# A change to a kernel

A Trainium2 kernel in raw Bass. Each change is traced through the code before it is run; then its result is given, and at the end why.

## The inputs

From the reference program:

~~~python
kernel_name = 'mk_gps_d1_gnn_r8_0d0820'
~~~

The reference program's inputs, by name, type and shape:

~~~text
x: float32 [1250, 512]
src: int32 [40000]
dst: int32 [40000]
L0_gnn_W1: float32 [512, 1024]
L0_gnn_b1: float32 [1024]
L0_gnn_W2: float32 [1024, 512]
L0_gnn_b2: float32 [512]
L0_gnn_eps: float32 [1]
L0_mix_W_qkv: float32 [1536, 512]
L0_mix_W_out: float32 [512, 512]
L0_mix_b_out: float32 [512]
L0_ffn_router_w: float32 [16, 512]
L0_ffn_router_b: float32 [16]
L0_ffn_w1: float32 [16, 256, 512]
L0_ffn_b1: float32 [16, 256]
L0_ffn_w2: float32 [16, 512, 256]
L0_ffn_b2: float32 [16, 512]
~~~

## The kernel

This version passes the check below. Parts that the changes do not touch are left out, as marked.

~~~python
from contextlib import ExitStack
import concourse.bass as bass
from concourse import mybir
P = 128
N = 1250
D = 512
NT = 10
LAST = N - (NT - 1) * P
KD = D // P
HEADS, DH = 8, 64
PAIRS = HEADS // 2
BLOCKS = [(0, 418), (418, 416), (834, 416)]
BW = 418
FC_TILES = [range(0, 3), range(3, 6), range(6, 8), range(8, 10)]
LN_GROUPS = NT // 2
NEEDS = [-(-(o + n) // P) for o, n in BLOCKS]
HID = 1024
KH = HID // P
EDGES = 40000
CE = 125
CP = 80
CJ = 4
NC = CP * CJ
WD = 32
NW = NT * P // WD
WPG = P // WD
WCOL = NT * WD
RING = 8
WBUF = 4
OHW = P + WCOL
USUAL = [-(-EDGES * min(WD, N - w * WD) // (N * CE)) + 1 for w in range(NW)]
FIRST = [sum(USUAL[:w]) for w in range(NW + 1)]
EXP = 16
DFF = 256
KF = DFF // P
EW = KD * DFF + KF * D
MAXT = 2 * N // P + EXP + 5
EPS = 1e-5
SCALE = DH ** -0.5
CAP = NT * P
XS_ROWS = EXP * CAP + 6 * P
FILLS = [range(i * (XS_ROWS // P) // HEADS * P, (i + 1) * (XS_ROWS // P) // HEADS * P) for i in range(HEADS)]
FAR_DOWN = -3.0e38
WHOLE = 12582912.0
FAR = 1000.0
def layer(nc, x, src, dst, wqkv, wo, bo, gw1, gb1, gw2, gb2, geps, rw, rb, ew, eb1, eb2, out):
    f32r = mybir.dt.float32r
    f32, f16, bf16, i32 = mybir.dt.float32, mybir.dt.float16, mybir.dt.bfloat16, mybir.dt.int32
    ALU = mybir.AluOpType
    ACT = mybir.ActivationFunctionType
    X = mybir.AxisListType.X
    xn_rows = nc.dram_tensor("xn_rows", [NT * P, D], f32, kind="Internal").ap()
    base_rows = nc.dram_tensor("base_rows", [NT * P, D], f32, kind="Internal").ap()
    xs = nc.dram_tensor("slots", [XS_ROWS, D], f32, kind="Internal").ap()
    with ExitStack() as ctx:
        def sb(name, shape, dt=f32):
            return ctx.enter_context(nc.sbuf_tensor(name, shape, dt))
        def sem(name):
            return ctx.enter_context(nc.semaphore(name))
        SLAB = 198848
        SLAB_AT = -(-nc.sbuf_base // 32) * 32
        arena = sb("arena", [P, SLAB // 4])
        def at(a, shape, parts=P):
            n = 1
            for s in shape:
                n *= s
            v = arena[0:parts, a // 4:a // 4 + n]
            if len(shape) == 2:
                v = v.rearrange("p (a b) -> p a b", b=shape[1])
            if len(shape) == 3:
                v = v.rearrange("p (a b c) -> p a b c", b=shape[1], c=shape[2])
            return v
        def split_tensor(name, a, shape):
            return nc.alloc_sbuf_tensor_at(name, [P] + shape, f32r, offset=SLAB_AT + a, align_bytes=8)
        A_T, RINGB, VALB = 0, 10240, 24576
        XN, RSTT, SET0 = 27216, 47696, 68176
        SETB = 3 * 4 * N + 120
        TMPK = SET0 + SETB
        SET1 = 88416
        NPB = 2
        RSTB = RINGB + 7680
        SPAREB = RSTB + 4 * D
        QT, KT, VT = 117408, 137408, 157888
        XR = VT + 4 * NT * D
        K32, Q32, VAT = SET0, VT, SET1 + 8192
        PROBS = SET0 + 4 * PAIRS * N
        xn = at(XN, [NT, D])
# ... lines 88 to 98 left out
        NCP = NC + max(USUAL)
# ... lines 100 to 120 left out
        HB = 3 * P
# ... lines 122 to 124 left out
        xr = at(VT + NT * D * 4, [NT, D])
        x2n_t = at(VT + NT * D * 4 - 4096, [2, KD, P])
        x2n = at(XN, [NT, D])
        E_BASE = 16384 // 4
        def expert_at(e):
            return E_BASE + (EXP - 1 - e) * EW
        S = 4 * (E_BASE + EXP * EW)
# ... lines 132 to 136 left out
        def small(k, *shape):
            return at(640 * k, list(shape))
        logits, prob, tmp, oh1, oh2, rank, gates = (small(k, NT, EXP) for k in range(7))
# ... lines 140 to 146 left out
        gates_t = at(S + 14336, [NT * P], parts=EXP)
        w1_now = at(S + 19456, [2, KD * DFF])
        ident = sb("ident", [P, P])
# ... lines 150 to 152 left out
        bias_b2, bias_bo = sb("bias_b2", [P, D]), sb("bias_bo", [P, D])
# ... lines 154 to 176 left out
        b2_sb = sb("b2_sb", [EXP, D])
# ... lines 178 to 191 left out
        bank = [ctx.enter_context(nc.psum_tensor(f"bank{i}", [P, 512], f32)) for i in range(8)]
        AV, AW, NB = 4, (5, 7), 6
        x_in = [sem(f"x_in{i}") for i in range(LN_GROUPS)]
        edges_in, bias_in, b1_in, rw_in, rb_in, b2_in, eps_in = (
            sem(s) for s in ("edges_in", "bias_in", "b1_in", "rw_in", "rb_in", "b2_in", "eps_in"))
        wk_in, wq_in, wv_in, w1_in, w2_in, wo_in, eb1_in = (sem(s) for s in ("wk_in", "wq_in", "wv_in", "w1_in", "w2_in", "wo_in", "eb1_in"))
        ew_in = [sem(f"ew_in{e}") for e in range(EXP)]
        zero_filled = sem("zero_filled")
        xpad_ready, zeros_ready, pool_chain, consts_ready = (
            sem(s) for s in ("xpad_ready", "zeros_ready", "pool_chain", "consts_ready"))
        base_ready = sem("base_ready")
        dve_chain, var_ready, std_ready, xn_ready = (sem(s) for s in ("dve_chain", "var_ready", "std_ready", "xn_ready"))
        xnt_ps, xnt_saved = sem("xnt_ps"), sem("xnt_saved")
        proj_ps, proj_saved = sem("proj_ps"), sem("proj_saved")
        edge_ready, edge_ps, edge_saved, min_ps = (sem(s) for s in ("edge_ready", "edge_ps", "edge_saved", "min_ps"))
        marks_ready, mins_ps, mincol_ready, bounds_ready = (
            sem(s) for s in ("marks_ready", "mins_ps", "mincol_ready", "bounds_ready"))
        onehots_ready, onehots_used = sem("onehots_ready"), sem("onehots_used")
        spare_ready, spare_used, spare_in = sem("spare_ready"), sem("spare_used"), sem("spare_in")
        xn_stored, base_stored, base_in, xn_hi_ready, xn_lo_ready = (
            sem(n) for n in ("xn_stored", "base_stored", "base_in", "xn_hi_ready", "xn_lo_ready"))
        spare_chain, spare_waited = sem("spare_chain"), sem("spare_waited")
        chunks_ready, cols_ready = sem("chunks_ready"), sem("cols_ready")
        window_saved = sem("window_saved")
        neigh_ps, rst_ready, rstt_ps, rstt_saved = (sem(s) for s in ("neigh_ps", "rst_ready", "rstt_ps", "rstt_saved"))
# ... lines 217 to 223 left out
        mix_ps, x2_ready = sem("mix_ps"), sem("x2_ready")
# ... lines 225 to 228 left out
        gates_ready, gt_ps, gt_saved, gb_ps, gb_added = (
            sem(s) for s in ("gates_ready", "gt_ps", "gt_saved", "gb_ps", "gb_added"))
        scattered, w_ready = sem("scattered"), sem("w_ready")
        xg_in = [sem(f"xg_in{i}") for i in range(2)]
# ... lines 233 to 242 left out
        def rows(t):
            return LAST if t == NT - 1 else P
# ... lines 245 to 248 left out
        NPROJ = len(projections)
        steps = [(p, b, t) for p in range(PAIRS) for b in range(len(BLOCKS)) for t in range(NT)]
        NS = len(steps)
        NM = PAIRS * len(BLOCKS)
        NPRE = NPROJ + NT
        HIGH_FROM = 8
        PREP, FROM, EARLY = 4, 8, 8
        EVERY = 3.35
        pe_after, act_after, dve_after = ([[] for _ in range(NPRE + NS)] for _ in range(3))
        def start(w):
            return FROM + w * (NPRE - FROM) / EARLY if w < EARLY else NPRE + (w - EARLY) * EVERY
        summed = []
        def used(made):
            return made + (2 if made >= NPRE - 1 else 1)
# ... lines 263 to 284 left out
        @block.sync
        def _(sp):
            xv = x[0:(NT - 1) * P, :].rearrange("(t p) d -> p t d", p=P)
            def tiles_of_x(i):
                sp.dma_start(xr[:, 2 * i:min(2 * i + 2, NT - 1), :],
                             xv[:, 2 * i:min(2 * i + 2, NT - 1), :]).then_inc(x_in[i], 16)
            def columns_of_w(i, landed):
                sp.dma_start(w_qkv[:, (i + 1) % 3, :, :], wqkv[:, :, i * D:(i + 1) * D]).then_inc(landed, 16)
            tiles_of_x(0)
            tiles_of_x(1)
            tiles_of_x(2)
            columns_of_w(1, wk_in)
            tiles_of_x(3)
            columns_of_w(0, wq_in)
            tiles_of_x(4)
            sp.wait_ge(xpad_ready, 1)
            sp.dma_start(xr[0:LAST, NT - 1, :], x[(NT - 1) * P:N, :]).then_inc(x_in[LN_GROUPS - 1], 16)
            columns_of_w(2, wv_in)
            sp.dma_start(eb1_sb[:, :], eb1.rearrange("(c p) -> p c", p=P),
                         allow_slow_non_contiguous=True).then_inc(eb1_in, 16)
            sp.wait_ge(xn_ready, NT)
            sp.dma_start(xn_rows.rearrange("(t p) d -> p t d", p=P), xn[:, :, :]).then_inc(xn_stored, 16)
            sp.wait_ge(base_ready, NT)
            sp.dma_start(base_rows.rearrange("(t p) d -> p t d", p=P), xr[:, :, :]).then_inc(base_stored, 16)
            sp.wait_ge(zeros_ready, 1)
            for i, fill in enumerate(FILLS):
                sp.wait_ge(qk_ps, 1 + i * NS // len(FILLS))
                sp.dma_start(xs[fill.start:fill.stop, :].rearrange("(t p) d -> p t d", p=P),
                             zeros.unsqueeze(1).to_broadcast([P, len(fill) // P, D])).then_inc(zero_filled, 16)
                if i == 5:
                    sp.dma_start(w_o[:, :, :], wo).then_inc(wo_in, 16)
            def expert(e):
                sp.dma_start(arena[:, expert_at(e):expert_at(e) + EW], ew[e]).then_inc(ew_in[e], 16)
            def rows_of(i):
                return xs[bass.ds(sp.value_load(tbase[0:1, bass.ds(i, 1)], min_val=0, max_val=XS_ROWS - P), P), :]
            sp.wait_ge(rst_ready, NT)
            sp.dma_start(xr[:, :, :], base_rows.rearrange("(t p) d -> p t d", p=P)).then_inc(base_in, 16)
            sp.wait_ge(av_step, NS)
            sp.dma_start(w1[:, :, :], gw1).then_inc(w1_in, 16)
            sp.dma_start(w2[:, :, :], gw2).then_inc(w2_in, 16)
            sp.wait_ge(rstt_ps, NT)
            for e in (0, EXP - 1):
                expert(e)
            sp.wait_ge(hid_ps, KH * len(FC_TILES))
            for e in (9, 10, 11):
                expert(e)
            sp.wait_ge(route_ready, 1)
            sp.wait_ge(scattered, 16 * 2 * NT)
            for a in range(2):
                sp.dma_start(xg[:, a, :], rows_of(a)).then_inc(xg_in[a], 16)
            for a in range(2):
                sp.wait_ge(xgt_ps[a], 1)
                sp.dma_start(xg[:, a, :], rows_of(2 + a)).then_inc(xg_in[a], 16)
            for e in (12, 13, 14):
                expert(e)
            n = sp.value_load(npair[0:1, 0:1], min_val=1, max_val=(MAXT - 3) // 2)
            with sp.Fori(0, n) as j:
                for a in range(2):
                    sp.wait_ge(xgt_ps[a], j + 2)
                    sp.dma_start(xg[:, a, :], rows_of(2 * j + 4 + a)).then_inc(xg_in[a], 16)
                for a in range(2):
                    sp.wait_ge(y_saved[a], j + 2)
                    sp.dma_start(rows_of(2 * j + a), y_sb[:, a, :]).then_inc(y_stored[a], 16)
            for a in range(2):
                sp.wait_ge(xg_in[a], 16 * (n + 2))
            for t in range(NT):
                sp.wait_ge(res_ready, t + 1)
                sp.dma_start(out[t * P:t * P + rows(t), :], xr[0:rows(t), t, :]).then_inc(stored, 16)
            sp.wait_ge(stored, 16 * NT)
        @block.gpsimd
        def _(pool):
            count = [0]
            def link(ins):
                count[0] += 1
                ins.then_inc(pool_chain, 1)
                pool.wait_ge(pool_chain, count[0])
# ... lines 361 to 373 left out
            pool.dma_start(eps_c[:, :], geps.partition_broadcast(P)).then_inc(eps_in, 16)
            pool.dma_start(b2_sb[:, :], eb2).then_inc(b2_in, 16)
            link(pool.memset(seen[:, :], 0.0))
            link(pool.memset(seen_f[:, :], 0.0))
# ... lines 378 to 387 left out
            def ramp(t, pattern, base=0, per_partition=0):
                link(pool.iota(t, pattern=pattern, base=base, channel_multiplier=per_partition,
                               allow_small_or_imprecise_dtypes=True))
# ... lines 391 to 398 left out
            pool.sem_inc(consts_ready, 1)
            pool.wait_ge(bias_in, 32)
            link(pool.tensor_tensor(bias_b2[:, :], bias_b2[:, :], bias_bo[:, :], ALU.add))
            for t in range(NT):
                pool.wait_ge(xn_ready, t + 1)
                link(pool.tensor_tensor(xr[:, t, :], xr[:, t, :], xn[:, t, :], ALU.add))
                link(pool.tensor_tensor(xr[:, t, :], xr[:, t, :], bias_b2[:, :], ALU.add))
                pool.sem_inc(base_ready, 1)
            pool.wait_ge(edge_ps, 1)
            link(pool.memset(zeros, 0.0))
            pool.sem_inc(zeros_ready, 1)
            def split_pair(p):
                pool.wait_ge(proj_saved, 6 * (p + 1))
                for hi, lo, of, ready in ((k_hi, k_lo, k_t, k_split), (q_hi, q_lo, q_t, q_split)):
                    link(pool.tensor_copy(hi[p][:, :], of[:, p, :]))
                    link(pool.tensor_tensor(lo[p][:, :], of[:, p, :], hi[p][:, :].bitcast(f32), ALU.subtract))
                    pool.sem_inc(ready, 1)
            def window_columns(w):
                if w == 0:
                    pool.wait_ge(chunks_ready, 1)
                if w >= WBUF:
                    pool.wait_ge(onehots_ready, FIRST[w - WBUF + 1])
                n = USUAL[w]
                lo = pool.value_load(bounds[0:1, w, 0:1], min_val=0, max_val=NC - 1)
                to = window_cols[:, w % WBUF, :, 0:n]
                link(pool.tensor_copy(to, edge_cols[:, :, bass.ds(lo, n)]))
                link(pool.tensor_scalar(to[:, 0, :], to[:, 0, :], float(-WCOL * w), None, ALU.add))
                pool.sem_inc(cols_ready, 1)
# ... lines 427 to 429 left out
            def link_spare(ins):
                ins.then_inc(spare_chain, 1)
                pool.reg_add(links, links, 1)
                pool.wait_ge(spare_chain, pool.snap(links, min_val=1, max_val=16 * NW * NC))
                pool.sem_inc(spare_waited, 1)
            def spare_chunks(w):
                both = pool.value_load(extras[0:1, w // 2:w // 2 + 1], min_val=0, max_val=2 * NC)
                with pool.If(both > 0):
                    pool.wait_ge(xn_stored, 16)
                    for v in (w, w + 1):
                        spare_window(v)
            def spare_window(w):
                extra = pool.value_load(bounds[0:1, w, 1:2], min_val=0, max_val=NC)
                with pool.If(extra > 0):
# ... lines 444 to 446 left out
                    with pool.Fori(0, extra):
                        pool.wait_ge(spare_used, pool.snap(pairs, min_val=0, max_val=NW * NC) + 1)
                        pool.sem_inc(spare_waited, 1)
                        link_spare(pool.tensor_copy(
                            spare_col[:, :, :], edge_cols[:, :, bass.ds(pool.snap(chunk, min_val=0, max_val=NC - 1), 1)]))
# ... lines 452 to 463 left out
                        pool.indirect_dma_start(
                            out=spare_rows, out_offset=None, in_=xn_rows,
                            in_offset=bass.IndirectOffsetOnAxis(ap=spare_i[:, :], axis=0)).then_inc(spare_in, 16)
                        pool.tensor_scalar(spare_to, iota16[0:CE, 0:P], to, None, ALU.is_equal).then_inc(spare_ready, 1)
                        pool.reg_add(pairs, pairs, 1)
                        pool.reg_add(chunk, chunk, 1)
                    pool.wait_ge(spare_ready, pool.snap(pairs, min_val=1, max_val=NW * NC))
                    pool.sem_inc(spare_waited, 1)
            for _, what, i in sorted([(start(max(w - 2, 0)), "cols", w) for w in range(NW)]
                                     + [(6 * (p + 1) + 0.5, "split", p) for p in range(PAIRS)]
                                     + [(summed[w // WPG], "spare", w) for w in range(0, NW, 2)]):
                {"cols": window_columns, "spare": spare_chunks, "split": split_pair}[what](i)
            pool.wait_ge(zero_filled, 16 * HEADS)
            for t in range(NT):
                pool.wait_ge(slots_ready, 1 + sum(1 for tiles in FC_TILES if tiles[-1] < t))
                for k in range(2):
                    pool.indirect_dma_start(
                        out=xs, out_offset=bass.IndirectOffsetOnAxis(ap=slot[0:rows(t), k, t:t + 1], axis=0),
                        in_=x2n[0:rows(t), t, :], in_offset=None).then_inc(scattered, 16)
            for e in range(EXP):
                pool.wait_ge(ew_in[e], 16)
                pool.sem_inc(w_ready, 1)
            pool.wait_ge(route_ready, 1)
            n = pool.value_load(npair[0:1, 0:1], min_val=1, max_val=(MAXT - 3) // 2)
            for a in range(2):
                pool.wait_ge(y_stored[a], 16 * n + 16)
# ... lines 490 to 498 left out
        def _(act):
            copy = ACT.Copy
            def deviation(i):
                act.wait_ge(var_ready, i + 1)
                act.activation(std[:, 2 * i:2 * i + 2], std[:, 2 * i:2 * i + 2], ACT.Sqrt).then_inc(std_ready, 1)
            def save_turned(t):
                act.wait_ge(xnt_ps, t + 1)
                act.activation(xn_t[:, :, t * P:(t + 1) * P],
                               bank[6 + t % 2][:, :].rearrange("p (k n) -> p k n", k=KD),
                               copy).then_inc(xnt_saved, 1)
            deviation(0)
            deviation(1)
            def graph(turn):
                for what, i in act_after[turn]:
                    if what == "window":
                        act.wait_ge(onehots_used, FIRST[i + 1] + (i + 1) % 2)
                        g = i // WPG
                        if i % WPG == 0 and g >= 2:
                            act.wait_ge(neigh_ps, g - 1)
                        act.activation(a_t[:, g % 2, :, (i % WPG) * WD:(i % WPG + 1) * WD],
                                       bank[AW[i % 2]][:, 0:WCOL].rearrange("p (b d) -> p b d", b=NT),
                                       copy).then_inc(window_saved, 1)
                    else:
                        act.wait_ge(rstt_ps, i + 1)
                        act.activation(rst_t[:, :, i * P:(i + 1) * P],
                                       bank[NB][:, :].rearrange("p (k n) -> p k n", k=KD), copy).then_inc(rstt_saved, 1)
            for g, (which, p, b) in enumerate(projections):
                o, n = BLOCKS[b]
# ... lines 527 to 531 left out
                if which == "k":
                    act.activation(k_t[:, p, o:o + n], bank[g % 5][:, 0:n], copy).then_inc(proj_saved, 1)
                else:
                    act.activation(q_t[:, p, o:o + n], bank[g % 5][:, 0:n], copy, scale=SCALE).then_inc(proj_saved, 1)
                if g == 0:
                    deviation(4)
                if HIGH_FROM <= g < HIGH_FROM + NT:
                    if g == HIGH_FROM:
                        act.wait_ge(base_stored, 16)
                        act.wait_ge(xn_stored, 16)
                    t = g - HIGH_FROM
                    act.activation(xn_hi[t][:, :], xn[:, t, :], copy).then_inc(xn_hi_ready, 1)
                graph(g)
            for t in range(NT):
                act.wait_ge(proj_ps, NPROJ + t + 1)
                act.activation(v_sb[:, t, :], bank[(NPROJ + t) % 5][:, :], copy).then_inc(v_saved, 1)
                graph(NPROJ + t)
            def save_attention(m):
                p, b = m // len(BLOCKS), m % len(BLOCKS)
                o, n = BLOCKS[b]
                act.wait_ge(av_step, NT * (m + 1))
                act.activation(o_t[:, p, o:o + n], bank[AV][:, 0:n], copy).then_inc(av_saved, 1)
            for s, (p, b, t) in enumerate(steps):
                n = BLOCKS[b][1]
# ... lines 556 to 567 left out
            def exponents(f):
                tt = slice(FC_TILES[f][0], FC_TILES[f][-1] + 1)
                act.wait_ge(shifted_ready, f + 1)
                act.activation(prob[:, tt, :], logits[:, tt, :], ACT.Exp).then_inc(exp_ready, 1)
# ... lines 572 to 574 left out
            for f, tiles in enumerate(FC_TILES):
                n = min(N, tiles[-1] * P + P) - tiles[0] * P
                if tiles[0]:
                    act.wait_ge(mix_ps, tiles[0])
                for m in range(KH):
                    if tiles[0] == 0:
                        act.activation(w2_hi[:, m, :], w2[:, m, :], copy).then_inc(w2_hi_ready, 1)
                    act.wait_ge(hid_ps, g + 1)
                    act.activation(h_32[:, m, 0:n], bank[g % 4][:, 0:n], ACT.Relu, bias=b1[:, m:m + 1])
# ... lines 584 to 588 left out
                for t in tiles:
# ... lines 590 to 594 left out
                    act.activation(x2n_t[:, t % 2, :, :], bank[6][:, :].rearrange("p (k n) -> p k n", k=KD),
                                   copy).then_inc(x2nt_saved, 1)
            act.wait_ge(mix_ps, NT)
            for e in range(1, 9):
                act.dma_start(arena[:, expert_at(e):expert_at(e) + EW], ew[e]).then_inc(ew_in[e], 16)
            exponents(len(FC_TILES) - 1)
            for t in range(NT):
                act.wait_ge(gt_ps, t + 1)
                act.activation(gates_t[:, t * P:(t + 1) * P], bank[t % 2][0:EXP, 0:P], copy).then_inc(gt_saved, 1)
            for a in range(2):
                act.wait_ge(xgt_ps[a], 1)
                act.activation(xg_t[:, a, :, :], bank[4 + a][:, :].rearrange("p (k n) -> p k n", k=KD),
                               copy).then_inc(xgt_saved[a], 1)
            act.wait_ge(eb1_in, 16)
            act.wait_ge(route_ready, 1)
            n = act.value_load(npair[0:1, 0:1], min_val=1, max_val=(MAXT - 3) // 2)
            with act.Fori(0, n) as j:
# ... lines 612 to 618 left out
                for a in range(2):
                    act.wait_ge(xgt_ps[a], j + 2)
                    act.activation(xg_t[:, a, :, :], bank[4 + a][:, :].rearrange("p (k n) -> p k n", k=KD),
                                   copy).then_inc(xgt_saved[a], 1)
        @block.vector
        def _(dve):
            count = [0]
            def link(ins):
                count[0] += 1
                ins.then_inc(dve_chain, 1)
                dve.wait_ge(dve_chain, count[0])
            def spread(i):
                dve.wait_ge(x_in[i], 32 if i == LN_GROUPS - 1 else 16)
                if i == LN_GROUPS - 1:
                    dve.wait_ge(xpad_ready, 1)
                for t in (2 * i, 2 * i + 1):
                    ins = dve.bn_stats(stats[:, t, :], xr[:, t, :])
                link(ins)
                for t in (2 * i, 2 * i + 1):
                    ins = dve.bn_aggr(mv[:, t, :], stats[:, t, :])
                link(ins)
                dve.tensor_scalar_add(std[:, 2 * i:2 * i + 2], mv[:, 2 * i:2 * i + 2, 1], EPS).then_inc(var_ready, 1)
# ... lines 641 to 702 left out
            def do(what, i, k=0):
                if what == "pair":
                    if k == 0:
                        dve.wait_ge(cols_ready, i + 1)
                    q = FIRST[i] + k
                    if q >= RING:
                        dve.wait_ge(onehots_used, q - RING + 2)
                    at_slot = (q % RING) * OHW
                    dve.tensor_scalar(ring[:, at_slot:at_slot + P], iota16[0:CE, 0:P],
                                      window_cols[:, i % WBUF, 1, k:k + 1], None, ALU.is_equal)
                    dve.tensor_scalar(ring[:, at_slot + P:at_slot + OHW], iota16[0:CE, :],
                                      window_cols[:, i % WBUF, 0, k:k + 1], None,
                                      ALU.is_equal).then_inc(onehots_ready, 1)
                else:
                    dve.wait_ge(neigh_ps, i + 1)
                    if i >= 1:
                        dve.wait_ge(rstt_ps, i)
                    link(dve.scalar_tensor_tensor(out=rst, in0=xn_hi[i][:, :].bitcast(f32), scalar=eps1[:, 0:1],
                                                  in1=bank[NB][:, :], op0=ALU.mult, op1=ALU.add))
                    dve.scalar_tensor_tensor(out=rst, in0=xn_lo[i][:, :].bitcast(f32), scalar=eps1[:, 0:1],
                                             in1=rst, op0=ALU.mult, op1=ALU.add).then_inc(rst_ready, 1)
            for turn in range(FROM, NPRE):
                if HIGH_FROM < turn <= HIGH_FROM + NT:
                    t = turn - HIGH_FROM - 1
                    dve.wait_ge(xn_hi_ready, t + 1)
                    dve.tensor_tensor(xn_lo[t][:, :], xn[:, t, :], xn_hi[t][:, :].bitcast(f32),
                                      ALU.subtract).then_inc(xn_lo_ready, 1)
                for what in dve_after[turn]:
                    do(*what)
# ... lines 732 to 741 left out
                        do(*what)
            for t in range(NT):
                r = rows(t)
                dve.wait_ge(base_in, 16)
                dve.wait_ge(out_ps, t + 1)
                dve.tensor_tensor(xr[0:r, t, :], xr[0:r, t, :], bank[(5 + t) % 8][0:r, :], ALU.add).then_inc(out_added, 1)
            def over_e(a, n):
                return a.unsqueeze(2).to_broadcast([P, n, EXP])
            def over_t(a, n):
                return a.unsqueeze(1).to_broadcast([P, n, EXP])
# ... lines 752 to 792 left out
            def tally(f):
                tiles = FC_TILES[f]
                mask_v = mask16[:, tiles[0] * EXP:(tiles[-1] + 1) * EXP].rearrange("p (t e) -> p e t", e=EXP)
                link(dve.tensor_reduce(total, mask_v, X, ALU.add))
                link(dve.tensor_tensor(seen_f[:, :], seen_f[:, :], total, ALU.add))
                link(dve.tensor_copy(seen[:, :], seen_f[:, :]))
            def weigh(f):
                tiles = FC_TILES[f]
                n, tt = len(tiles), slice(tiles[0], tiles[-1] + 1)
                pr = prob[:, tt, :]
                dve.wait_ge(exp_ready, f + 1)
                link(dve.tensor_reduce(red2[:, tt], pr, X, ALU.add))
                link(dve.reciprocal(red3[:, tt], red2[:, tt]))
                link(dve.tensor_tensor(pr, pr, over_e(red3[:, tt], n), ALU.mult))
                dve.tensor_reduce(gate[:, 0, tt], pr, X, ALU.max)
                link(dve.tensor_tensor(tmp[:, tt, :], pr, oh2[:, tt, :], ALU.mult))
                dve.tensor_reduce(gate[:, 1, tt], tmp[:, tt, :], X, ALU.add)
                mask_v = mask16[:, tiles[0] * EXP:(tiles[-1] + 1) * EXP].rearrange("p (t e) -> p t e", e=EXP)
                link(dve.tensor_tensor(gates[:, tt, :], pr, mask_v, ALU.mult))
                dve.sem_inc(gates_ready, 1)
# ... lines 813 to 864 left out
                                          op0=ALU.mult, op1=ALU.add))
            dve.sem_inc(route_ready, 1)
            weigh(len(FC_TILES) - 1)
            for t in range(NT):
                r = rows(t)
                dve.wait_ge(gb_ps, t + 1)
                dve.tensor_tensor(xr[0:r, t, :], xr[0:r, t, :], bank[2 + t % 2][0:r, :], ALU.add).then_inc(gb_added, 1)
            for a in range(2):
                dve.sem_inc(y_saved[a], 1)
                dve.sem_inc(y_stored[a], 16)
            def take_w1(a, i):
                e = dve.value_load(te[0:1, bass.ds(i, 1)], min_val=0, max_val=EXP - 1)
                lies = dve.value_load(lies_at[0:1, bass.ds(i, 1)], min_val=expert_at(EXP - 1), max_val=expert_at(0))
                dve.wait_ge(w_ready, e + 1)
                dve.tensor_copy(w1_now[:, a, :], arena[:, bass.ds(lies, KD * DFF)]).then_inc(w1_ready[a], 1)
            for a in range(2):
                take_w1(a, a)
# ... lines 882 to 889 left out
                    dve.tensor_copy(y_sb[:, a, :], bank[6 + a][:, :]).then_inc(y_saved[a], 1)
            for t in range(NT):
                r = rows(t)
                dve.wait_ge(yg_in[t], 32)
                link(dve.scalar_tensor_tensor(out=xr[0:r, t, :], in0=yg[0:r, 0, t, :], scalar=gate[0:r, 0, t:t + 1],
                                              in1=xr[0:r, t, :], op0=ALU.mult, op1=ALU.add))
                dve.scalar_tensor_tensor(out=xr[0:r, t, :], in0=yg[0:r, 1, t, :], scalar=gate[0:r, 1, t:t + 1],
                                         in1=xr[0:r, t, :], op0=ALU.mult, op1=ALU.add).then_inc(res_ready, 1)
        @block.tensor
        def _(pe):
            pe.sem_inc(spare_used, 1)
            pe.wait_ge(consts_ready, 1)
            def turn_xn(t):
                pe.wait_ge(xn_ready, t + 1)
                if t >= 2:
                    pe.wait_ge(xnt_saved, t - 1)
                for k in range(KD):
                    ins = pe.transpose(bank[6 + t % 2][:, k * P:(k + 1) * P], xn[:, t, k * P:(k + 1) * P], ident[:, :])
                ins.then_inc(xnt_ps, 1)
            def lay_out_edges(part):
                if part == 0:
                    pe.wait_ge(marks_ready, 1)
                    pe.transpose(bank[AW[0]][0:2 * NW, 0:CP], marks2, ident[0:CP, 0:CP]).then_inc(mins_ps, 1)
                elif part == 1:
                    pe.wait_ge(mincol_ready, 1)
                    pe.transpose(bank[NB][0:1, 0:CP], mincol[:, :], ident[0:CP, 0:CP]).then_inc(min_ps, 1)
                elif part == 2:
                    pe.wait_ge(bounds_ready, 1)
# ... lines 918 to 927 left out
            def product(w, of, at_slot, start, stop):
                return pe.matmul(bank[AW[w % 2]][:, 0:WCOL], of[:, at_slot:at_slot + P],
                                 of[:, at_slot + P:at_slot + OHW], start=start, stop=stop, skip_group_check=True)
            def count_pair(w, k):
                if k == 0 and w >= 2:
                    pe.wait_ge(window_saved, w - 1)
                q = FIRST[w] + k
                pe.wait_ge(onehots_ready, q + 1)
                product(w, ring, (q % RING) * OHW, k == 0, k == USUAL[w] - 1).then_inc(onehots_used, 1)
# ... lines 937 to 963 left out
            def turn_sums(g):
                pe.wait_ge(rst_ready, g + 1)
                for k in range(KD):
                    ins = pe.transpose(bank[NB][:, k * P:(k + 1) * P], rst[:, k * P:(k + 1) * P], ident[:, :])
                ins.then_inc(rstt_ps, 1)
            def graph(turn):
                if turn == FROM:
                    pe.wait_ge(edge_saved, 2)
                for what in pe_after[turn]:
                    {"pair": count_pair, "sum": neighbours, "turn": turn_sums}[what[0]](*what[1:])
# ... lines 974 to 1055 left out
            def mix(t, first, hidden):
                r = rows(t)
                c = (t - first) * P
                if t >= 2:
                    pe.wait_ge(x2_ready, t - 1)
                for m in range(KH):
                    if t == first:
                        pe.wait_ge(hid_lo, hidden + m + 1)
                    for i, (h, w) in enumerate(((h_hi, w2_hi[:, m, :]), (h_lo, w2_hi[:, m, :]), (h_hi, w2_lo[:, m, :]))):
                        ins = pe.matmul(bank[4 + t % 2][0:r, :], h[:, m, c:c + r], w,
                                        start=(m == 0 and i == 0), stop=(m == KH - 1 and i == 2))
                ins.then_inc(mix_ps, 1)
            def turn_x2n(t):
                pe.wait_ge(x2n_ready, t + 1)
                if t:
                    pe.wait_ge(x2nt_saved, t)
                for k in range(KD):
                    ins = pe.transpose(bank[6][:, k * P:(k + 1) * P], x2n[:, t, k * P:(k + 1) * P], ident[:, :])
                ins.then_inc(x2nt_ps, 1)
            def route(t):
                pe.wait_ge(x2nt_saved, t + 1)
                f = sum(1 for tiles in FC_TILES if tiles[-1] < t)
                if f and t == FC_TILES[f][0]:
                    pe.wait_ge(slots_ready, f)
                for k in range(KD):
                    ins = pe.matmul(bank[7][:, t * EXP:(t + 1) * EXP], x2n_t[:, t % 2, k, :], rw_sb[:, k, :],
                                    start=(k == 0), stop=(k == KD - 1))
                ins.then_inc(logit_ps, 1)
            def ranks(f):
                def ahead(to, of, mask, start, stop):
                    return pe.matmul(bank[7][:, to * EXP:(to + 1) * EXP], of[:, :], mask, start=start, stop=stop,
                                     skip_group_check=True)
                tiles = FC_TILES[f]
                masks = [mask16[:, t * EXP:(t + 1) * EXP] for t in tiles]
                pe.wait_ge(mask_ready, f + 1)
                for i, t in enumerate(tiles):
                    ahead(NT + t, ones, seen[:, :], True, False)
                    for mask in masks[:i]:
                        ahead(NT + t, ones, mask, False, False)
                    ins = ahead(NT + t, tri, masks[i], False, True)
                if tiles[-1] == NT - 1:
                    ahead(2 * NT, ones, seen[:, :], True, False)
                    for mask in masks:
                        ins = ahead(2 * NT, ones, mask, False, mask is masks[-1])
                ins.then_inc(rank_ps, 1)
# ... lines 1101 to 1132 left out
            turn_x2n(NT - 1)
            route(NT - 1)
            ranks(len(FC_TILES) - 1)
            pe.wait_ge(b2_in, 16)
            for f, tiles in enumerate(FC_TILES):
                pe.wait_ge(gates_ready, f + 1)
                for t in tiles:
                    if t >= 2:
                        pe.wait_ge(gt_saved, t - 1)
                    pe.transpose(bank[t % 2][0:EXP, 0:P], gates[:, t, :], ident[:, :]).then_inc(gt_ps, 1)
                for t in tiles:
                    r = rows(t)
                    pe.wait_ge(gt_saved, t + 1)
                    if t >= 2:
                        pe.wait_ge(gb_added, t - 1)
                    pe.matmul(bank[2 + t % 2][0:r, :], gates_t[:, t * P:t * P + r], b2_sb[:, :],
                              start=True, stop=True).then_inc(gb_ps, 1)
            def turn_rows(a):
                for k in range(KD):
                    ins = pe.transpose(bank[4 + a][:, k * P:(k + 1) * P], xg[:, a, k * P:(k + 1) * P], ident[:, :])
                ins.then_inc(xgt_ps[a], 1)
            pe.wait_ge(x2_ready, NT)
            for a in range(2):
                pe.wait_ge(xg_in[a], 16)
                turn_rows(a)
            pe.wait_ge(route_ready, 1)
            n = pe.value_load(npair[0:1, 0:1], min_val=1, max_val=(MAXT - 3) // 2)
            with pe.Fori(0, n) as j:
                e = [pe.value_load(te[0:1, bass.ds(2 * j + a, 1)], min_val=0, max_val=EXP - 1) for a in range(2)]
# ... lines 1162 to 1173 left out
                for a in range(2):
                    pe.wait_ge(xg_in[a], 16 * (j + 2))
                    turn_rows(a)
                for a in range(2):
# ... lines 1178 to 1182 left out
                                        arena[:, bass.ds(lies[a] + KD * DFF + k * D, D)],
                                        start=(k == 0), stop=(k == KF - 1))
                    ins.then_inc(y_ps[a], 1)
def kernel(x, src, dst, L0_gnn_W1, L0_gnn_b1, L0_gnn_W2, L0_gnn_b2, L0_gnn_eps, L0_mix_W_qkv, L0_mix_W_out,
           L0_mix_b_out, L0_ffn_router_w, L0_ffn_router_b, L0_ffn_w1, L0_ffn_b1, L0_ffn_w2, L0_ffn_b2):
    import numpy as np
    import concourse.bacc as bacc
    from concourse.bass_utils import run_bass_kernel_spmd
    def by_partition(w):
        w = np.asarray(w)
        return np.ascontiguousarray(w.reshape(-1, P, w.shape[1]).transpose(1, 0, 2))
    w1t = np.asarray(L0_ffn_w1).transpose(0, 2, 1).reshape(EXP, KD, P, DFF).transpose(0, 2, 1, 3).reshape(EXP, P, -1)
    w2t = np.asarray(L0_ffn_w2).transpose(0, 2, 1).reshape(EXP, KF, P, D).transpose(0, 2, 1, 3).reshape(EXP, P, -1)
    arrays = {
        "x": x, "src": src, "dst": dst,
        "wqkv": by_partition(np.asarray(L0_mix_W_qkv).T), "wo": by_partition(np.asarray(L0_mix_W_out).T),
        "bo": L0_mix_b_out, "gw1": by_partition(L0_gnn_W1), "gb1": np.asarray(L0_gnn_b1).reshape(KH, P).T,
        "gw2": by_partition(L0_gnn_W2), "gb2": L0_gnn_b2, "geps": L0_gnn_eps,
        "rw": by_partition(np.asarray(L0_ffn_router_w).T), "rb": L0_ffn_router_b,
        "ew": np.concatenate([w1t, w2t], axis=2), "eb1": np.asarray(L0_ffn_b1).reshape(-1), "eb2": L0_ffn_b2,
    }
    arrays = {f"in_{k}": np.ascontiguousarray(a) for k, a in arrays.items()}
    nc = bacc.Bacc("TRN2", target_bir_lowering=False, num_devices=1)
    args = [nc.dram_tensor(k, a.shape, mybir.dt.from_np(a.dtype), kind="ExternalInput").ap() for k, a in arrays.items()]
    out = nc.dram_tensor("out", (N, D), mybir.dt.float32, kind="ExternalOutput").ap()
    layer(nc, *args, out)
    r = run_bass_kernel_spmd(nc, [arrays], core_ids=[0])
    return r.results[0]["out"]
~~~

## The check

Each version is built for the chip and then run in the instruction-level simulator with its race detector on. The run must end, and the outputs must be finite and agree with the reference within bounds. A version can fail by a data race, a semaphore race, a deadlock, NaN or inf, wrong values, a read of memory that it has not written, or a refusal by the build. The simulator fills memory that was never written with NaN and refuses most reads of bytes that still belong to an earlier tile.

## Change 1, to the kernel above

~~~diff
--- before.py
+++ after.py
@@ -50,7 +50,6 @@
     ACT = mybir.ActivationFunctionType
     X = mybir.AxisListType.X
     xn_rows = nc.dram_tensor("xn_rows", [NT * P, D], f32, kind="Internal").ap()
-    base_rows = nc.dram_tensor("base_rows", [NT * P, D], f32, kind="Internal").ap()
     xs = nc.dram_tensor("slots", [XS_ROWS, D], f32, kind="Internal").ap()
     with ExitStack() as ctx:
         def sb(name, shape, dt=f32):
@@ -199,7 +198,7 @@
         zero_filled = sem("zero_filled")
         xpad_ready, zeros_ready, pool_chain, consts_ready = (
             sem(s) for s in ("xpad_ready", "zeros_ready", "pool_chain", "consts_ready"))
-        base_ready = sem("base_ready")
+        base_ready, bias_ready = sem("base_ready"), sem("bias_ready")
         dve_chain, var_ready, std_ready, xn_ready = (sem(s) for s in ("dve_chain", "var_ready", "std_ready", "xn_ready"))
         xnt_ps, xnt_saved = sem("xnt_ps"), sem("xnt_saved")
         proj_ps, proj_saved = sem("proj_ps"), sem("proj_saved")
@@ -208,8 +207,8 @@
             sem(s) for s in ("marks_ready", "mins_ps", "mincol_ready", "bounds_ready"))
         onehots_ready, onehots_used = sem("onehots_ready"), sem("onehots_used")
         spare_ready, spare_used, spare_in = sem("spare_ready"), sem("spare_used"), sem("spare_in")
-        xn_stored, base_stored, base_in, xn_hi_ready, xn_lo_ready = (
-            sem(n) for n in ("xn_stored", "base_stored", "base_in", "xn_hi_ready", "xn_lo_ready"))
+        xn_stored, xn_hi_ready, xn_lo_ready = (sem(n) for n in ("xn_stored", "xn_hi_ready", "xn_lo_ready"))
+        base_in = [sem(f"base_in{i}") for i in range(LN_GROUPS)]
         spare_chain, spare_waited = sem("spare_chain"), sem("spare_waited")
         chunks_ready, cols_ready = sem("chunks_ready"), sem("cols_ready")
         window_saved = sem("window_saved")
@@ -285,18 +284,18 @@
         @block.sync
         def _(sp):
             xv = x[0:(NT - 1) * P, :].rearrange("(t p) d -> p t d", p=P)
-            def tiles_of_x(i):
+            def tiles_of_x(i, landed):
                 sp.dma_start(xr[:, 2 * i:min(2 * i + 2, NT - 1), :],
-                             xv[:, 2 * i:min(2 * i + 2, NT - 1), :]).then_inc(x_in[i], 16)
+                             xv[:, 2 * i:min(2 * i + 2, NT - 1), :]).then_inc(landed, 16)
             def columns_of_w(i, landed):
                 sp.dma_start(w_qkv[:, (i + 1) % 3, :, :], wqkv[:, :, i * D:(i + 1) * D]).then_inc(landed, 16)
-            tiles_of_x(0)
-            tiles_of_x(1)
-            tiles_of_x(2)
+            tiles_of_x(0, x_in[0])
+            tiles_of_x(1, x_in[1])
+            tiles_of_x(2, x_in[2])
             columns_of_w(1, wk_in)
-            tiles_of_x(3)
+            tiles_of_x(3, x_in[3])
             columns_of_w(0, wq_in)
-            tiles_of_x(4)
+            tiles_of_x(4, x_in[4])
             sp.wait_ge(xpad_ready, 1)
             sp.dma_start(xr[0:LAST, NT - 1, :], x[(NT - 1) * P:N, :]).then_inc(x_in[LN_GROUPS - 1], 16)
             columns_of_w(2, wv_in)
@@ -304,8 +303,6 @@
                          allow_slow_non_contiguous=True).then_inc(eb1_in, 16)
             sp.wait_ge(xn_ready, NT)
             sp.dma_start(xn_rows.rearrange("(t p) d -> p t d", p=P), xn[:, :, :]).then_inc(xn_stored, 16)
-            sp.wait_ge(base_ready, NT)
-            sp.dma_start(base_rows.rearrange("(t p) d -> p t d", p=P), xr[:, :, :]).then_inc(base_stored, 16)
             sp.wait_ge(zeros_ready, 1)
             for i, fill in enumerate(FILLS):
                 sp.wait_ge(qk_ps, 1 + i * NS // len(FILLS))
@@ -317,8 +314,14 @@
                 sp.dma_start(arena[:, expert_at(e):expert_at(e) + EW], ew[e]).then_inc(ew_in[e], 16)
             def rows_of(i):
                 return xs[bass.ds(sp.value_load(tbase[0:1, bass.ds(i, 1)], min_val=0, max_val=XS_ROWS - P), P), :]
-            sp.wait_ge(rst_ready, NT)
-            sp.dma_start(xr[:, :, :], base_rows.rearrange("(t p) d -> p t d", p=P)).then_inc(base_in, 16)
+            sp.wait_ge(neigh_ps, NT)
+            xn_v = xn_rows.rearrange("(t p) d -> p t d", p=P)
+            for i in range(LN_GROUPS):
+                if i == LN_GROUPS - 1:
+                    sp.wait_ge(xpad_ready, 2)
+                    sp.dma_start(xr[0:LAST, NT - 1, :], x[(NT - 1) * P:N, :]).then_inc(base_in[i], 16)
+                tiles_of_x(i, base_in[i])
+                sp.dma_start(xn[:, 2 * i:2 * i + 2, :], xn_v[:, 2 * i:2 * i + 2, :]).then_inc(base_in[i], 16)
             sp.wait_ge(av_step, NS)
             sp.dma_start(w1[:, :, :], gw1).then_inc(w1_in, 16)
             sp.dma_start(w2[:, :, :], gw2).then_inc(w2_in, 16)
@@ -335,8 +338,6 @@
             for a in range(2):
                 sp.wait_ge(xgt_ps[a], 1)
                 sp.dma_start(xg[:, a, :], rows_of(2 + a)).then_inc(xg_in[a], 16)
-            for e in (12, 13, 14):
-                expert(e)
             n = sp.value_load(npair[0:1, 0:1], min_val=1, max_val=(MAXT - 3) // 2)
             with sp.Fori(0, n) as j:
                 for a in range(2):
@@ -399,11 +400,7 @@
             pool.sem_inc(consts_ready, 1)
             pool.wait_ge(bias_in, 32)
             link(pool.tensor_tensor(bias_b2[:, :], bias_b2[:, :], bias_bo[:, :], ALU.add))
-            for t in range(NT):
-                pool.wait_ge(xn_ready, t + 1)
-                link(pool.tensor_tensor(xr[:, t, :], xr[:, t, :], xn[:, t, :], ALU.add))
-                link(pool.tensor_tensor(xr[:, t, :], xr[:, t, :], bias_b2[:, :], ALU.add))
-                pool.sem_inc(base_ready, 1)
+            pool.sem_inc(bias_ready, 1)
             pool.wait_ge(edge_ps, 1)
             link(pool.memset(zeros, 0.0))
             pool.sem_inc(zeros_ready, 1)
@@ -473,6 +470,13 @@
                                      + [(6 * (p + 1) + 0.5, "split", p) for p in range(PAIRS)]
                                      + [(summed[w // WPG], "spare", w) for w in range(0, NW, 2)]):
                 {"cols": window_columns, "spare": spare_chunks, "split": split_pair}[what](i)
+            pool.wait_ge(rst_ready, NT)
+            link(pool.memset(xr[96:P, NT - 1, :], 0.0))
+            pool.sem_inc(xpad_ready, 1)
+            for t in range(NT):
+                r = rows(t)
+                pool.wait_ge(base_in[t // 2], 48 if t // 2 == LN_GROUPS - 1 else 32)
+                pool.tensor_tensor(xr[0:r, t, :], xr[0:r, t, :], xn[0:r, t, :], ALU.add).then_inc(base_ready, 1)
             pool.wait_ge(zero_filled, 16 * HEADS)
             for t in range(NT):
                 pool.wait_ge(slots_ready, 1 + sum(1 for tiles in FC_TILES if tiles[-1] < t))
@@ -480,9 +484,19 @@
                     pool.indirect_dma_start(
                         out=xs, out_offset=bass.IndirectOffsetOnAxis(ap=slot[0:rows(t), k, t:t + 1], axis=0),
                         in_=x2n[0:rows(t), t, :], in_offset=None).then_inc(scattered, 16)
+            pool.wait_ge(xg_in[1], 16)
+            pool.wait_ge(mix_ps, NT)
+            late = [3, 4, 5, 6, 7, 8, 12, 13, 14]
+            def load_next():
+                e = late.pop(0)
+                pool.dma_start(arena[:, expert_at(e):expert_at(e) + EW], ew[e]).then_inc(ew_in[e], 16)
+            load_next()
+            load_next()
             for e in range(EXP):
                 pool.wait_ge(ew_in[e], 16)
                 pool.sem_inc(w_ready, 1)
+                if e >= 3 and late:
+                    load_next()
             pool.wait_ge(route_ready, 1)
             n = pool.value_load(npair[0:1, 0:1], min_val=1, max_val=(MAXT - 3) // 2)
             for a in range(2):
@@ -536,10 +550,8 @@
                 if g == 0:
                     deviation(4)
                 if HIGH_FROM <= g < HIGH_FROM + NT:
-                    if g == HIGH_FROM:
-                        act.wait_ge(base_stored, 16)
-                        act.wait_ge(xn_stored, 16)
                     t = g - HIGH_FROM
+                    act.wait_ge(xn_ready, t + 1)
                     act.activation(xn_hi[t][:, :], xn[:, t, :], copy).then_inc(xn_hi_ready, 1)
                 graph(g)
             for t in range(NT):
@@ -595,16 +607,20 @@
                     act.activation(x2n_t[:, t % 2, :, :], bank[6][:, :].rearrange("p (k n) -> p k n", k=KD),
                                    copy).then_inc(x2nt_saved, 1)
             act.wait_ge(mix_ps, NT)
-            for e in range(1, 9):
+            for e in range(1, 3):
                 act.dma_start(arena[:, expert_at(e):expert_at(e) + EW], ew[e]).then_inc(ew_in[e], 16)
             exponents(len(FC_TILES) - 1)
-            for t in range(NT):
-                act.wait_ge(gt_ps, t + 1)
-                act.activation(gates_t[:, t * P:(t + 1) * P], bank[t % 2][0:EXP, 0:P], copy).then_inc(gt_saved, 1)
+            for tiles in FC_TILES[:-1]:
+                for t in tiles:
+                    act.wait_ge(gt_ps, t + 1)
+                    act.activation(gates_t[:, t * P:(t + 1) * P], bank[t % 2][0:EXP, 0:P], copy).then_inc(gt_saved, 1)
             for a in range(2):
                 act.wait_ge(xgt_ps[a], 1)
                 act.activation(xg_t[:, a, :, :], bank[4 + a][:, :].rearrange("p (k n) -> p k n", k=KD),
                                copy).then_inc(xgt_saved[a], 1)
+            for t in FC_TILES[-1]:
+                act.wait_ge(gt_ps, t + 1)
+                act.activation(gates_t[:, t * P:(t + 1) * P], bank[t % 2][0:EXP, 0:P], copy).then_inc(gt_saved, 1)
             act.wait_ge(eb1_in, 16)
             act.wait_ge(route_ready, 1)
             n = act.value_load(npair[0:1, 0:1], min_val=1, max_val=(MAXT - 3) // 2)
@@ -724,6 +740,8 @@
             for turn in range(FROM, NPRE):
                 if HIGH_FROM < turn <= HIGH_FROM + NT:
                     t = turn - HIGH_FROM - 1
+                    dve.wait_ge(xn_stored, 16)
+                    dve.wait_ge(xnt_ps, t + 1)
                     dve.wait_ge(xn_hi_ready, t + 1)
                     dve.tensor_tensor(xn_lo[t][:, :], xn[:, t, :], xn_hi[t][:, :].bitcast(f32),
                                       ALU.subtract).then_inc(xn_lo_ready, 1)
@@ -742,7 +760,10 @@
                         do(*what)
             for t in range(NT):
                 r = rows(t)
-                dve.wait_ge(base_in, 16)
+                dve.wait_ge(base_ready, t + 1)
+                if t == 0:
+                    dve.wait_ge(bias_ready, 1)
+                link(dve.tensor_tensor(xr[0:r, t, :], xr[0:r, t, :], bias_b2[0:r, :], ALU.add))
                 dve.wait_ge(out_ps, t + 1)
                 dve.tensor_tensor(xr[0:r, t, :], xr[0:r, t, :], bank[(5 + t) % 8][0:r, :], ALU.add).then_inc(out_added, 1)
             def over_e(a, n):
@@ -865,10 +886,6 @@
                                           op0=ALU.mult, op1=ALU.add))
             dve.sem_inc(route_ready, 1)
             weigh(len(FC_TILES) - 1)
-            for t in range(NT):
-                r = rows(t)
-                dve.wait_ge(gb_ps, t + 1)
-                dve.tensor_tensor(xr[0:r, t, :], xr[0:r, t, :], bank[2 + t % 2][0:r, :], ALU.add).then_inc(gb_added, 1)
             for a in range(2):
                 dve.sem_inc(y_saved[a], 1)
                 dve.sem_inc(y_stored[a], 16)
@@ -890,6 +907,9 @@
                     dve.tensor_copy(y_sb[:, a, :], bank[6 + a][:, :]).then_inc(y_saved[a], 1)
             for t in range(NT):
                 r = rows(t)
+                dve.wait_ge(gb_ps, t + 1)
+                link(dve.tensor_tensor(xr[0:r, t, :], xr[0:r, t, :], bank[2 + t % 2][0:r, :], ALU.add))
+                dve.sem_inc(gb_added, 1)
                 dve.wait_ge(yg_in[t], 32)
                 link(dve.scalar_tensor_tensor(out=xr[0:r, t, :], in0=yg[0:r, 0, t, :], scalar=gate[0:r, 0, t:t + 1],
                                               in1=xr[0:r, t, :], op0=ALU.mult, op1=ALU.add))
@@ -1133,28 +1153,24 @@
             turn_x2n(NT - 1)
             route(NT - 1)
             ranks(len(FC_TILES) - 1)
-            pe.wait_ge(b2_in, 16)
-            for f, tiles in enumerate(FC_TILES):
-                pe.wait_ge(gates_ready, f + 1)
-                for t in tiles:
-                    if t >= 2:
-                        pe.wait_ge(gt_saved, t - 1)
-                    pe.transpose(bank[t % 2][0:EXP, 0:P], gates[:, t, :], ident[:, :]).then_inc(gt_ps, 1)
-                for t in tiles:
-                    r = rows(t)
-                    pe.wait_ge(gt_saved, t + 1)
-                    if t >= 2:
-                        pe.wait_ge(gb_added, t - 1)
-                    pe.matmul(bank[2 + t % 2][0:r, :], gates_t[:, t * P:t * P + r], b2_sb[:, :],
-                              start=True, stop=True).then_inc(gb_ps, 1)
             def turn_rows(a):
                 for k in range(KD):
                     ins = pe.transpose(bank[4 + a][:, k * P:(k + 1) * P], xg[:, a, k * P:(k + 1) * P], ident[:, :])
                 ins.then_inc(xgt_ps[a], 1)
+            def turn_gates(f):
+                pe.wait_ge(gates_ready, f + 1)
+                for t in FC_TILES[f]:
+                    if t >= 2:
+                        pe.wait_ge(gt_saved, t - 1)
+                    pe.transpose(bank[t % 2][0:EXP, 0:P], gates[:, t, :], ident[:, :]).then_inc(gt_ps, 1)
+            for f in range(len(FC_TILES) - 1):
+                turn_gates(f)
             pe.wait_ge(x2_ready, NT)
             for a in range(2):
                 pe.wait_ge(xg_in[a], 16)
                 turn_rows(a)
+            turn_gates(len(FC_TILES) - 1)
+            pe.wait_ge(gt_saved, NT)
             pe.wait_ge(route_ready, 1)
             n = pe.value_load(npair[0:1, 0:1], min_val=1, max_val=(MAXT - 3) // 2)
             with pe.Fori(0, n) as j:
@@ -1183,6 +1199,13 @@
                                         arena[:, bass.ds(lies[a] + KD * DFF + k * D, D)],
                                         start=(k == 0), stop=(k == KF - 1))
                     ins.then_inc(y_ps[a], 1)
+            pe.wait_ge(b2_in, 16)
+            for t in range(NT):
+                r = rows(t)
+                if t >= 2:
+                    pe.wait_ge(gb_added, t - 1)
+                pe.matmul(bank[2 + t % 2][0:r, :], gates_t[:, t * P:t * P + r], b2_sb[:, :],
+                          start=True, stop=True).then_inc(gb_ps, 1)
 def kernel(x, src, dst, L0_gnn_W1, L0_gnn_b1, L0_gnn_W2, L0_gnn_b2, L0_gnn_eps, L0_mix_W_qkv, L0_mix_W_out,
            L0_mix_b_out, L0_ffn_router_w, L0_ffn_router_b, L0_ffn_w1, L0_ffn_b1, L0_ffn_w2, L0_ffn_b2):
     import numpy as np
~~~

### Trace

1. Diff hunks, in order.
 - `base_rows`, `base_stored` and the scalar `base_in` go; `bias_ready` and five `base_in[i]` semaphores come.
 - SP: `tiles_of_x` takes a semaphore. The base store goes. After `neigh_ps` reaches NT, x is reloaded into `xr` and `xn_rows` into `xn`. Experts 12-14 leave SP.
 - Pool: the early base sums go. A second pad memset, ten adds and nine expert loads come.
 - ACT: `xn_hi` waits on `xn_ready`. Only experts 1-2 are loaded. Gate copies are split 8 + 2.
 - DVE: `xn_lo` waits on `xn_stored` and `xnt_ps`. Bias is added in the out loop. The `gb` add moves after the expert loop.
 - PE: gate transposes are split. The `gb` matmuls (banks 2, 3) move after the expert loop.

2. Bytes. `xr` starts at 157888 + 20480 = 178368 and ends at 198848, the slab end. `xn` and `x2n` both take 27216..47696. The addresses of `xn_hi` and `xn_lo` are left out. The old waits on `base_stored` and `xn_stored` before the first `xn_hi` write fit `xn_hi` lying over `xr` and `xn_lo` over `xn`. That reading is used below.

3. Can ACT now write `xn_hi[t]` over an `xr` tile still being read? The Pool sums and the base store were the later readers of `xr`, and both are removed. The remaining reader is the first normalisation, and ACT has `act.wait_ge(xn_ready, t + 1)`. By g = 8 the projections printed before it already span all token blocks. Closed on the printed lines.

4. Can `xn_lo[t]` destroy `xn[t]` too early? Readers of `xn[t]` are the store, the transpose and the ACT copy. DVE waits for `xn_stored` 16, `xnt_ps` t+1 and `xn_hi_ready` t+1, one for each. SP's store needs only `xn_ready` NT, so no cycle forms.

5. SP reloads on `neigh_ps` NT, where it used to wait for `rst_ready` NT. DVE reads `xn_hi[i]` and `xn_lo[i]` after `neigh_ps` i+1. Does a reload hit them? There is a single `bank[NB]`, and `turn_sums(g)` writes it after `rst_ready` g+1. When sum 9 has finished, sums 0..8 must have been turned, so `rst_ready` is at least 9; the waits inside `neighbours` are left out. Groups 0..3 touch tiles 0..7 only. Group 4 has `sp.wait_ge(xpad_ready, 2)`, which Pool raises after `rst_ready` NT, so tiles 8 and 9 are safe as well.

6. Is the `xn_rows` read ordered after its write? DVE waited on `xn_stored` before any `xn_lo_ready`, the sums use those tiles, and SP waits on the sums. DRAM order does not rest on the queue.

7. Semaphore totals. Groups 0..3 get two DMAs: 32. Group 4 gets tile 9, tile 8 (`min(10, 9)` cuts the slice) and `xn`: 48. Pool waits for exactly `48 if t // 2 == LN_GROUPS - 1 else 32`. The Trainium skill's DMA page warns that partial counts on a shared semaphore say nothing about which bytes have landed; only full totals are used here. `xpad_ready` goes from 1 to 2, long after the waits for 1.

8. Pad rows. LAST = 98. The memset covers partitions 96..127 and is linked, and the DMA of rows 0..97 follows it. Rows 98..127 become 0 where they used to hold the bias sum. Pool and DVE add on 0:98 only. The scatter takes `rows(t)` rows and the output too. Mask handling of pads is left out; the values are finite.

9. Pool adds: t = 0 waits 32, t = 5 waits `base_in[2]`, t = 9 waits 48. Tiles are disjoint, and all operands are in SBUF, legal for that engine. DVE waits `base_ready` t+1, takes `bias_ready` at t = 0 (raised after the linked bias add), and links its bias add before adding the bank. `x2n[t]` later overwrites `xn[t]`, but DVE has seen all ten `base_ready` by then.

10. Could another tensor sit in `xn` or `xr` between reload and use? Those bytes held `xn_lo` and `xn_hi` until the sums ended, during attention, and `x2n` lives there with `w1` and `w2`. Buffers active in either period cannot share them. The zeros memset lost its `xn_ready` predecessor; it still has `pool.wait_ge(edge_ps, 1)`. Its address is left out.

11. Experts. Expert e starts at 16384 + (15-e)·8192 bytes: 14 at 24576, 13 at 32768, 12 at 40960, all over `x2n`. Pool waits `xg_in[1]` 16, which SP issues only after `scattered` 320 and `route_ready`. Experts 3..8 need mixing done: `pool.wait_ge(mix_ps, NT)`.
 Run: 3 and 4 before the loop, then 5 at e = 3, 6 at 4, 7 at 5, 8 at 6, 12 at 7, 13 at 8, 14 at 9. Nine loads, and each is issued before its own `ew_in` wait. 0 and 15, 9-11 and 1-2 come from SP and ACT.

12. Deadlock around the gates? PE turns tiles 0..7, where t = 7 needs `gt_saved` 6. ACT saves those eight, then both take xg rows. PE then needs `gates_ready` 4, from `weigh(3)`, whose exponent ACT has already issued. Tile 8 needs `gt_saved` 7 and tile 9 needs 8: both available. ACT saves 8 and 9, PE sees NT. SP's xg needs Pool's scatter, which precedes Pool's new wait. DVE's `take_w1` needs Pool's `w_ready`, and Pool needs no DVE step after `route_ready`. No cycle.

13. PSUM. Gate banks 0 and 1 are drained by `gt_saved` NT before the expert loop. The `gb` matmuls at t = 0 and 1 write banks 2 and 3 with no wait of their own. If the hidden products use those banks, ACT has read them before PE's last y matmuls, which take ACT's result as operand; those lines are left out. For t ≥ 2, `gb_added` t-1 says tile t-2 was read, and `gb_added` is raised after a linked add. The page on PSUM calls for guarding by bank; these waits do that.

14. `gates_t` at S+14336 now lives through the loop, 5120 bytes up to S+19456 where `w1_now` starts, so no overlap there. Where `yg` (40960 bytes) lies is left out; the span from S to `xr` is 30912 bytes, so it cannot fit in that span alone. `b2_sb` is its own tensor and `b2_in` is still waited for.

15. Weighing: no printed line breaks an order or a count. The riskiest new access is the reload over tiles still read for the sums, closed by `sp.wait_ge(xpad_ready, 2)` for the last pair and by the single sum bank for the others. Remaining doubt lies in left-out addresses (`yg`, zeros) and loop banks. The forecast is a pass.

Verdict before the run: it passes the check (chance of passing: 80 in 100).

### Result

The version passed the check. It also gave the right result on a Trainium2 chip.

## Why change 1 passed

A near version read memory that it had not written, or went out of bounds:

~~~text
RuntimeError: Attempt to read data for sbuf tensor arena (id: 6) accessed memory that's potentially conflicting with
  - xn_hi9_68 (line 73, 
~~~

From that version to this one:

~~~diff
--- before.py
+++ after.py
@@ -319,5 +319,5 @@
             for i in range(LN_GROUPS):
                 if i == LN_GROUPS - 1:
-                    sp.wait_ge(rst_ready, NT)
+                    sp.wait_ge(xpad_ready, 2)
                     sp.dma_start(xr[0:LAST, NT - 1, :], x[(NT - 1) * P:N, :]).then_inc(base_in[i], 16)
                 tiles_of_x(i, base_in[i])
@@ -471,4 +471,7 @@
                                      + [(summed[w // WPG], "spare", w) for w in range(0, NW, 2)]):
                 {"cols": window_columns, "spare": spare_chunks, "split": split_pair}[what](i)
+            pool.wait_ge(rst_ready, NT)
+            link(pool.memset(xr[96:P, NT - 1, :], 0.0))
+            pool.sem_inc(xpad_ready, 1)
             for t in range(NT):
                 r = rows(t)
~~~

The lines that differ concern the pad of the last token tile. LAST is 98, and the reload writes only `xr[0:LAST, NT - 1, :]`, so rows 98 to 127 of tile 9 are not restored from DRAM. The message shows that `xn_hi9` shares arena bytes with something read through `arena`, so `xr` tile 9 likely lies under `xn_hi[9]`.

In the passing version `link(pool.memset(xr[96:P, NT - 1, :], 0.0))` rewrites those rows through `arena`, after `pool.wait_ge(rst_ready, NT)`. `sp.wait_ge(xpad_ready, 2)` then puts the 98-row load after it; rows 96 and 97 are overwritten by that load.

The near version had no such memset, and SP waited directly on `rst_ready`. The ordering against the sums was thus kept there too; what was missing was the write. The checker refused an arena read that still conflicted with `xn_hi9`. The message is cut off and does not name the reader; a left-out full-partition read of tile 9 is likely.

Before the change the pad was covered because the whole `xr[:, :, :]` came back from `base_rows`, all 128 rows. The deciding rule, that most reads of bytes still owned by another tensor are refused, comes from the message and the stated check.

The trace in hindsight. The forecast was right. Two statements do not hold as written, though neither changes the outcome. Step 3 speaks of projections printed before g = 8 and calls the point closed on printed lines, but the list `projections` is not printed. Step 12 says that Pool needs no DVE step after `route_ready`, but Pool later runs `pool.wait_ge(y_stored[a], 16 * n + 16)`, which rests on DVE's `dve.sem_inc(y_stored[a], 16)` and, through SP's stores, on DVE's `y_saved`. That wait stands after every `w_ready`, so it closes no cycle with `take_w1`. Step 8 touched the deciding line: it recorded that the memset covers 96..127 and the DMA rows 0..97, but weighed only whether pad values were finite, not whose bytes they were.

Step 15 named the reload's order as the riskiest access and credited `sp.wait_ge(xpad_ready, 2)`. The near run had that order from `rst_ready` and still failed, so the memset is what mattered.

Step 2's placement of `xn_hi` over `xr` was an inference; the message, with the memset of `xr` tile 9 that removed it, supports it for `xn_hi9`. Steps 5, 10, 13 and 14 leaned on left-out lines: the waits in `neighbours`, unseen buffer lifetimes, the loop's banks and the `yg` address. The result shows no fault from these.

To carry over. When a reload replaces a full-tile restore with one of only the valid rows, over bytes another tensor has used, check that the remaining pad rows are rewritten under the new name before any full-partition read, and not just that the reload is ordered.
